# Attention schedule: where the next unit's row maxima start in the first full segment, and the lift wait carried across segments

A Trainium2 kernel in raw Bass, reviewed for correctness before it was run.

## The reference

~~~python
import numpy as np
import jax
import jax.numpy as jnp
def _softmax(x, axis=-1):
    return jax.nn.softmax(x, axis=axis)
def _gelu(x):
    return jax.nn.gelu(x, approximate=True)
def _silu(x):
    return jax.nn.silu(x)
def _sigmoid(x):
    return jax.nn.sigmoid(x)
def _layernorm(x, axis=-1, eps=1e-05):
    m = jnp.mean(x, axis=axis, keepdims=True)
    v = jnp.var(x, axis=axis, keepdims=True)
    return (x - m) / jnp.sqrt(v + eps)
def _scatter_add(tgt, idx, src, axis=0):
    return tgt.at[idx].add(src)
def _segment_sum(src, seg, n):
    return jax.ops.segment_sum(src, seg, n)
kernel_name = 'mk_recurrent_d2_jaxref_r4_5af280'
def setup_inputs(seed: int=0):
    np.random.seed(seed)
    _w = jnp.asarray
    def _L0_attn_setup():
        import jax, jax.numpy as jnp
        import numpy as np
        D_MODEL = 256
        N_HEADS = 16
        D_HEAD = D_MODEL // N_HEADS
        SEQ = 1024
        BATCH = 1
        key = jax.random.key(seed)
        kx, kq, kk, kv, ko = jax.random.split(key, 5)
        scale = (1.0 / D_MODEL) ** 0.5
        return {'x': jax.random.normal(kx, (BATCH, SEQ, D_MODEL), dtype=jnp.float32), 'W_Q': jax.random.normal(kq, (D_MODEL, D_MODEL), dtype=jnp.float32) * scale, 'W_K': jax.random.normal(kk, (D_MODEL, D_MODEL), dtype=jnp.float32) * scale, 'W_V': jax.random.normal(kv, (D_MODEL, D_MODEL), dtype=jnp.float32) * scale, 'W_o': jax.random.normal(ko, (D_MODEL, D_MODEL), dtype=jnp.float32) * scale}
    _L0_attn_in = _L0_attn_setup()
    def _L0_ffn_setup():
        import jax, jax.numpy as jnp
        import numpy as np
        E, D, F = (8, 256, 1024)
        LN_EPS = 1e-05
        key = jax.random.key(seed)
        k = jax.random.split(key, 8)
        x = jax.random.normal(k[0], (4, 512, D), jnp.float32)
        centroids = jax.random.normal(k[1], (E, D), jnp.float32) * 0.1
        ln_g = jnp.ones((E, D), jnp.float32)
        ln_b = jnp.zeros((E, D), jnp.float32)
        w1 = jax.random.normal(k[2], (E, F, D), jnp.float32) * (1.0 / np.sqrt(D))
        b1 = jnp.zeros((E, F), jnp.float32)
        w2 = jax.random.normal(k[3], (E, D, F), jnp.float32) * (1.0 / np.sqrt(F))
        b2 = jnp.zeros((E, D), jnp.float32)
        return {'input_features': x, 'centroids': centroids, 'ln_g': ln_g, 'ln_b': ln_b, 'w1': w1, 'b1': b1, 'w2': w2, 'b2': b2}
    _L0_ffn_in = _L0_ffn_setup()
    def _L1_attn_setup():
        import jax, jax.numpy as jnp
        import numpy as np
        ROPE_THETA = 10000.0
        N_HEAD = 16
        def _rope(x, theta):
            T, D = (x.shape[-2], x.shape[-1])
            pos = jnp.arange(T, dtype=jnp.float32)
            inv_freq = 1.0 / theta ** (jnp.arange(0, D, 2, dtype=jnp.float32) / D)
            freqs = pos[:, None] * inv_freq[None, :]
            cos = jnp.cos(freqs).astype(x.dtype)[None, None]
            sin = jnp.sin(freqs).astype(x.dtype)[None, None]
            x_even = x[..., ::2]
            x_odd = x[..., 1::2]
            rot = jnp.stack((x_even * cos - x_odd * sin, x_even * sin + x_odd * cos), axis=-1)
            return rot.reshape(x.shape)
        key = jax.random.key(seed)
        ks = jax.random.split(key, 5)
        B, T, E = (4, 512, 256)
        s = 0.02
        return {'x': jax.random.normal(ks[0], (B, T, E), jnp.float32), 'Wqkv': jax.random.normal(ks[1], (E, 3 * E), jnp.float32) * s, 'bqkv': jax.random.normal(ks[2], (3 * E,), jnp.float32) * s, 'Wproj': jax.random.normal(ks[3], (E, E), jnp.float32) * s, 'bproj': jax.random.normal(ks[4], (E,), jnp.float32) * s}
    _L1_attn_in = _L1_attn_setup()
    def _L1_ffn_setup():
        import jax, jax.numpy as jnp
        import numpy as np
        B, S, H, I, E, K = (4, 512, 256, 256, 8, 2)
        LIMIT = 7.0
        ALPHA = 1.702
        EPS = 1e-05
        key = jax.random.key(seed)
        ks = jax.random.split(key, 5)
        x = jax.random.normal(ks[0], (B, S, H), dtype=jnp.float32)
        norm_weight = jnp.ones((H,), dtype=jnp.float32)
        gate_weight = (jax.random.normal(ks[1], (E, H), dtype=jnp.float32) / np.sqrt(H)).astype(jnp.bfloat16)
        gate_bias = jnp.zeros((E,), dtype=jnp.bfloat16)
        mlp1_weight = (jax.random.normal(ks[2], (E, 2 * I, H), dtype=jnp.float32) / np.sqrt(H)).astype(jnp.bfloat16)
        mlp1_bias = jnp.zeros((E, 2 * I), dtype=jnp.bfloat16)
        mlp2_weight = (jax.random.normal(ks[3], (E, H, I), dtype=jnp.float32) / np.sqrt(I)).astype(jnp.bfloat16)
        mlp2_bias = jnp.zeros((E, H), dtype=jnp.bfloat16)
        return {'x': x, 'norm_weight': norm_weight, 'gate_weight': gate_weight, 'gate_bias': gate_bias, 'mlp1_weight': mlp1_weight, 'mlp1_bias': mlp1_bias, 'mlp2_weight': mlp2_weight, 'mlp2_bias': mlp2_bias}
    _L1_ffn_in = _L1_ffn_setup()
    _d = {'L0_attn_x': _L0_attn_in['x'], 'L0_attn_W_Q': _L0_attn_in['W_Q'], 'L0_attn_W_K': _L0_attn_in['W_K'], 'L0_attn_W_V': _L0_attn_in['W_V'], 'L0_attn_W_o': _L0_attn_in['W_o'], 'L0_ffn_centroids': _L0_ffn_in['centroids'], 'L0_ffn_ln_g': _L0_ffn_in['ln_g'], 'L0_ffn_ln_b': _L0_ffn_in['ln_b'], 'L0_ffn_w1': _L0_ffn_in['w1'], 'L0_ffn_b1': _L0_ffn_in['b1'], 'L0_ffn_w2': _L0_ffn_in['w2'], 'L0_ffn_b2': _L0_ffn_in['b2'], 'L1_attn_Wqkv': _L1_attn_in['Wqkv'], 'L1_attn_bqkv': _L1_attn_in['bqkv'], 'L1_attn_Wproj': _L1_attn_in['Wproj'], 'L1_attn_bproj': _L1_attn_in['bproj'], 'L1_ffn_norm_weight': _L1_ffn_in['norm_weight'], 'L1_ffn_gate_weight': _L1_ffn_in['gate_weight'], 'L1_ffn_gate_bias': _L1_ffn_in['gate_bias'], 'L1_ffn_mlp1_weight': _L1_ffn_in['mlp1_weight'], 'L1_ffn_mlp1_bias': _L1_ffn_in['mlp1_bias'], 'L1_ffn_mlp2_weight': _L1_ffn_in['mlp2_weight'], 'L1_ffn_mlp2_bias': _L1_ffn_in['mlp2_bias']}
    _x0 = _d['L0_attn_x']
    _d['L0_attn_x'] = jax.random.normal(jax.random.fold_in(jax.random.key(seed), 1), (2, 2048, 256), dtype=_x0.dtype)
    del _x0
    return _d
def reference(L0_attn_x, L0_attn_W_Q, L0_attn_W_K, L0_attn_W_V, L0_attn_W_o, L0_ffn_centroids, L0_ffn_ln_g, L0_ffn_ln_b, L0_ffn_w1, L0_ffn_b1, L0_ffn_w2, L0_ffn_b2, L1_attn_Wqkv, L1_attn_bqkv, L1_attn_Wproj, L1_attn_bproj, L1_ffn_norm_weight, L1_ffn_gate_weight, L1_ffn_gate_bias, L1_ffn_mlp1_weight, L1_ffn_mlp1_bias, L1_ffn_mlp2_weight, L1_ffn_mlp2_bias):
    def _L0_attn_ref(x, W_Q, W_K, W_V, W_o):
        import jax, jax.numpy as jnp
        import numpy as np
        D_MODEL = 256
        N_HEADS = 16
        D_HEAD = D_MODEL // N_HEADS
        SEQ = 1024
        BATCH = 1
        B, S, _ = x.shape
        def heads(w):
            return (x @ w).reshape(B, S, N_HEADS, D_HEAD).transpose(0, 2, 1, 3)
        Q, K, V = (heads(W_Q), heads(W_K), heads(W_V))
        scores = jnp.einsum('bhqd,bhkd->bhqk', Q, K) / D_HEAD ** 0.5
        causal = jnp.triu(jnp.full((S, S), -jnp.inf, dtype=scores.dtype), k=1)
        scores = scores + causal
        probs = jax.nn.softmax(scores, axis=-1)
        out = jnp.einsum('bhqk,bhkd->bhqd', probs, V)
        out = out.transpose(0, 2, 1, 3).reshape(B, S, D_MODEL)
        return out @ W_o
    def _L0_ffn_ref(input_features, centroids, ln_g, ln_b, w1, b1, w2, b2):
        import jax, jax.numpy as jnp
        import numpy as np
        E, D, F = (8, 256, 1024)
        LN_EPS = 1e-05
        x = input_features.reshape(-1, D)
        aff = jax.lax.stop_gradient(x) @ centroids.T
        assign = jnp.argmax(aff, axis=1)
        onehot = jax.nn.one_hot(assign, E, dtype=x.dtype)
        mu = jnp.mean(x, axis=-1, keepdims=True)
        var = jnp.mean((x - mu) ** 2, axis=-1, keepdims=True)
        xhat = (x - mu) * jax.lax.rsqrt(var + LN_EPS)
        xn = xhat[None, :, :] * ln_g[:, None, :] + ln_b[:, None, :]
        h = jax.nn.relu(jnp.einsum('etd,efd->etf', xn, w1) + b1[:, None, :])
        y = x[None, :, :] + jnp.einsum('etf,edf->etd', h, w2) + b2[:, None, :]
        alpha = jax.nn.sigmoid(x @ centroids.T)
        a = alpha.T[:, :, None]
        gated = a * y + (1.0 - a) * x[None, :, :]
        out = jnp.einsum('te,etd->td', onehot, gated)
        return out.reshape(input_features.shape)
    def _L1_attn_ref(x, Wqkv, bqkv, Wproj, bproj):
        import jax, jax.numpy as jnp
        import numpy as np
        ROPE_THETA = 10000.0
        N_HEAD = 16
        def _rope(x, theta):
            T, D = (x.shape[-2], x.shape[-1])
            pos = jnp.arange(T, dtype=jnp.float32)
            inv_freq = 1.0 / theta ** (jnp.arange(0, D, 2, dtype=jnp.float32) / D)
            freqs = pos[:, None] * inv_freq[None, :]
            cos = jnp.cos(freqs).astype(x.dtype)[None, None]
            sin = jnp.sin(freqs).astype(x.dtype)[None, None]
            x_even = x[..., ::2]
            x_odd = x[..., 1::2]
            rot = jnp.stack((x_even * cos - x_odd * sin, x_even * sin + x_odd * cos), axis=-1)
            return rot.reshape(x.shape)
        B, T, E = x.shape
        H = N_HEAD
        D = E // H
        qkv = x @ Wqkv + bqkv
        q, k, v = jnp.split(qkv, 3, axis=-1)
        q = q.reshape(B, T, H, D).transpose(0, 2, 1, 3)
        k = k.reshape(B, T, H, D).transpose(0, 2, 1, 3)
        v = v.reshape(B, T, H, D).transpose(0, 2, 1, 3)
        q = _rope(q, ROPE_THETA)
        k = _rope(k, ROPE_THETA)
        scores = jnp.einsum('bhqd,bhkd->bhqk', q, k) * D ** (-0.5)
        causal = jnp.tril(jnp.ones((T, T), dtype=bool))
        scores = jnp.where(causal[None, None], scores, -jnp.inf)
        weights = jax.nn.softmax(scores, axis=-1)
        out = jnp.einsum('bhqk,bhkd->bhqd', weights, v)
        out = out.transpose(0, 2, 1, 3).reshape(B, T, E)
        return out @ Wproj + bproj
    def _L1_ffn_ref(x, norm_weight, gate_weight, gate_bias, mlp1_weight, mlp1_bias, mlp2_weight, mlp2_bias):
        import jax, jax.numpy as jnp
        import numpy as np
        B, S, H, I, E, K = (4, 512, 256, 256, 8, 2)
        LIMIT = 7.0
        ALPHA = 1.702
        EPS = 1e-05
        xc = x.astype(jnp.bfloat16)
        xf = xc.astype(jnp.float32)
        rms = jnp.mean(xf * xf, axis=-1, keepdims=True)
        normed = (xf * jax.lax.rsqrt(rms + EPS) * norm_weight).astype(jnp.bfloat16)
        nf = normed.astype(jnp.float32)
        logits = (jnp.einsum('bsh,eh->bse', nf, gate_weight.astype(jnp.float32)) + gate_bias.astype(jnp.float32)).astype(jnp.bfloat16).astype(jnp.float32)
        scores, idx = jax.lax.top_k(logits, K)
        w = jax.nn.softmax(scores, axis=-1)
        combine = jnp.sum(jax.nn.one_hot(idx, E, dtype=jnp.float32) * w[..., None], axis=-2)
        p1 = jnp.einsum('bsh,eoh->bseo', nf, mlp1_weight.astype(jnp.float32)) + mlp1_bias.astype(jnp.float32)
        g = jnp.minimum(p1[..., 0::2], LIMIT)
        lin = jnp.clip(p1[..., 1::2], -LIMIT, LIMIT)
        act = g * jax.nn.sigmoid(ALPHA * g) * (lin + 1.0)
        p2 = jnp.einsum('bsei,ehi->bseh', act, mlp2_weight.astype(jnp.float32)) + mlp2_bias.astype(jnp.float32)
        combined = jnp.einsum('bseh,bse->bsh', p2, combine)
        out = (xc + combined.astype(jnp.bfloat16)).astype(x.dtype)
        return out
    x = L0_attn_x
    xn = _layernorm(x, axis=-1)
    s = _L0_attn_ref(xn, L0_attn_W_Q, L0_attn_W_K, L0_attn_W_V, L0_attn_W_o)
    g = _silu(_L0_ffn_ref(xn, L0_ffn_centroids, L0_ffn_ln_g, L0_ffn_ln_b, L0_ffn_w1, L0_ffn_b1, L0_ffn_w2, L0_ffn_b2))
    x = x + s * g
    xn = _layernorm(x, axis=-1)
    s = _L1_attn_ref(xn, L1_attn_Wqkv, L1_attn_bqkv, L1_attn_Wproj, L1_attn_bproj)
    g = _silu(_L1_ffn_ref(xn, L1_ffn_norm_weight, L1_ffn_gate_weight, L1_ffn_gate_bias, L1_ffn_mlp1_weight, L1_ffn_mlp1_bias, L1_ffn_mlp2_weight, L1_ffn_mlp2_bias))
    x = x + s * g
    return x
_drawn_inputs = setup_inputs
def setup_inputs(seed=0):
    import zlib
    import numpy as np
    out = dict(_drawn_inputs(seed))
    spreads = {'L0_ffn_ln_g': (1.0, 0.6),
     'L0_ffn_ln_b': (0.0, 0.8),
     'L0_ffn_b1': (0.0, 0.8),
     'L0_ffn_b2': (0.0, 0.8),
     'L1_ffn_norm_weight': (1.0, 0.6),
     'L1_ffn_gate_bias': (0.0, 0.8),
     'L1_ffn_mlp1_bias': (0.0, 0.8),
     'L1_ffn_mlp2_bias': (0.0, 2.0)}
    factors = {'L1_attn_Wqkv': 8.0,
     'L1_attn_bqkv': 8.0,
     'L1_attn_Wproj': 7.272,
     'L1_attn_bproj': 12.747,
     'L1_ffn_gate_weight': 6.13,
     'L1_ffn_mlp1_weight': 5.711,
     'L1_ffn_mlp2_weight': 5.409}
    for name, (base, spread) in spreads.items():
        noise = np.random.default_rng([zlib.crc32(name.encode()), seed]).standard_normal(out[name].shape)
        drawn = base * np.exp(spread * noise) if base else spread * noise
        out[name] = jnp.asarray(drawn.astype(out[name].dtype))
    for name, factor in factors.items():
        out[name] = (out[name] * factor).astype(out[name].dtype)
    return out
~~~

## The kernel before

This version deadlocked:

~~~text
DeadlockException: Deadlock detected!
simulate(): machine quiescent with 52 timeline(s) still parked — deadlock:
  core 0 I-11995: parked on SemWait { wait: SyncWait { sync_type: semaphore, id: 116, ant_name: Some("s0_rowscores"), wait_mode: sem_ge_imm, wait_value: Some(163), wait_reg: None }, receive_overhead_ns: 7 }
  core 0 I-11997: parked on DeviceAcquire { device: Engine { engine: DVE, component: WAIT_STAGE }, role: OTHER, parts: DeviceParts { mask: 65535, mode: 0 } }
  core 0 I-11999: parked on DeviceAcquire { device: Engine { engine: DVE, component: WAIT_STAGE }, role: OTHER, parts: DeviceParts { mask: 65535, mode: 0 } }
  core 0 I-12001: parked on DeviceAcquire { device: Engine { engine: DVE, component: WAIT_STAGE }, role: OTHER, parts: DeviceParts { mask: 65535, mode: 0 } }
  core 0 I-12003: parked on DeviceAcquire { device: Engine { engine: DVE, component: WAIT_STAGE }, role: OTHER, parts: DeviceParts { mask: 65535, mode: 0 } }
  core 0 I-12005: parked on DeviceAcquire { device: Engine { engine: DVE, component: WAIT_STAGE }, role: OTHER, parts: DeviceParts { mask: 65535, mode: 0 } }
  core 0 I-12007: parked on DeviceAcquire { device: Engine { engine: DVE, component: WAIT_STAGE }, role: OTHER, parts: DeviceParts { mask: 65535, mode: 0 } }
  core 0 I-12009: parked on DeviceAcquire { device: Engine { engine: DVE, component: WAIT_STAGE }, role: OTHER, parts: DeviceParts { mask: 65535, mode: 0 } }
[cut]
~~~

Parts that the change does not touch are left out, as marked.

~~~python
from contextlib import ExitStack
import numpy as np
import concourse.bass as bass
from concourse import mybir
F32 = mybir.dt.float32
BF16 = mybir.dt.bfloat16
I32 = mybir.dt.int32
U32 = mybir.dt.uint32
ALU = mybir.AluOpType
ACT = mybir.ActivationFunctionType
AX = mybir.AxisListType
P = 128
D = 256
KD = D // P
H = 16
DH = D // H
HG = 4
NG = H // HG
GW = HG * DH
S = 2048
NB = 2
TS = S // P
NT = NB * TS
NU = NG * NB
NE = 8
F0 = 1024
F1 = 256
EPS = 1e-5
SLOT0 = 40
SLOT1 = 72
CH = 512
CT = CH // P
NC = S // CH
NPART = 6
KR = NPART * DH
MR = 2
BIG = -1.0e30
C_ID, C_UP, C_MQ, C_MK, C_ONE, C_K128, C_SLOT, C_PICK = 0, 128, 256, 384, 512, 640, 704, 784
C_COLS = 792
def constant_table():
# ... lines 41 to 49 left out
    t[:, C_PICK:C_PICK + NE] = NE - np.arange(NE)
    return t
def rotary_tables():
    inv = np.float32(1.0) / np.float32(10000.0) ** (np.arange(0, DH, 2, dtype=np.float32) / np.float32(DH))
    f = np.arange(S, dtype=np.float32)[:, None] * inv[None, :].astype(np.float32)
    lay = lambda a: np.ascontiguousarray(a.reshape(TS, P, DH // 2).transpose(1, 0, 2).reshape(P, -1))
    return lay(np.cos(f).astype(np.float32)), lay(np.sin(f).astype(np.float32))
class Core:
    def __init__(self, nc, stack):
        self.nc, self.stack, self.held = nc, stack, []
    def sb(self, name, shape, dt=F32, stack=None):
        return (stack or self.stack).enter_context(self.nc.sbuf_tensor(name, shape, dt))
    def ps(self, name, cols, dt=F32, stack=None):
        return (stack or self.stack).enter_context(self.nc.psum_tensor(name, [P, cols], dt))
    def sem(self, name):
        return self.stack.enter_context(self.nc.semaphore(name))
    def phase_sem(self, name):
        self.held.append(self.nc.alloc_semaphore(name))
        return self.held[-1]
    def end_phase(self):
        self.nc.clear_and_free_semaphores(self.held)
        self.held = []
        self.nc.all_engine_barrier()
    def dram(self, name, shape, dt=F32):
        return self.nc.dram_tensor(name, shape, dt).ap()
def bc(ap, axis, n):
    ap = ap.unsqueeze(axis)
    shape = list(ap.shape)
    shape[axis] = n
    return ap.to_broadcast(shape)
def load_constants(core, T):
    nc = core.nc
# ... lines 82 to 102 left out
def merge_stats(dve, bs, mean, dif, var, merged, call):
# ... lines 104 to 110 left out
    dve.wait_ge(merged, 6 * call + 6)
    return dve.scalar_tensor_tensor(var, dif, 0.25, var, ALU.mult, ALU.add)
def norm_project(core, T, L, x_dram, w_dram, X):
    nc = core.nc
    W3 = 3 * D
    NQ = 4
    TQ = NT // NQ
    NPAIR = NT // 2
    with ExitStack() as st:
# ... lines 120 to 155 left out
        if L:
# ... lines 157 to 172 left out
            squared = sem("squared")
        def pairs(eng, lo, hi, body):
            with eng.Fori(0, (hi - lo) // 2) as j:
                for v in range(2):
                    body(2 * j + (lo + v), v)
        def pipelined(eng, far, ahead, behind, upcoming, over):
            upcoming(0)
            for p in range(far):
                ahead(p, p, 0)
            for q in range(NQ):
                lo, hi = NPAIR // NQ * q, NPAIR // NQ * (q + 1)
                def body(p, v):
                    ahead(p + far, (v + far) % 2, q)
                    behind(p, v, q)
                pairs(eng, lo, hi - 2, body)
                if q + 1 < NQ:
                    upcoming(q + 1)
# ... lines 190 to 435 left out
def scores_of_layer1(core, T):
    nc = core.nc
    G = 4
    NGR = NT // G
# ... lines 440 to 520 left out
def route(core, T, L):
    nc = core.nc
    NCH = L + 1
    NV = NCH * NT
    NS = (SLOT1 if L else SLOT0) + 2
    with ExitStack() as st:
# ... lines 527 to 557 left out
        with nc.Block() as block:
            @block.vector
            def _(dve):
# ... lines 561 to 597 left out
                then(dve.tensor_reduce(eidf[:, :], past[:, :, :], AX.X, ALU.add))
                then(dve.tensor_scalar(eidf[:, :], eidf[:, :], float(NE - 1), None, ALU.min))
                dve.tensor_copy(T.eid[:, 0:NS], eidf[:, :])
                then(dve.tensor_tensor(where[:, :, :], src[:, :, :], tot[:, :, :], ALU.subtract))
# ... lines 602 to 642 left out
def experts0(core, T):
    nc = core.nc
    with ExitStack() as st:
# ... lines 646 to 648 left out
        FC = F0 // P
# ... lines 650 to 677 left out
        NS = SLOT0
# ... lines 679 to 796 left out
def experts1(core, T):
    nc = core.nc
    with ExitStack() as st:
# ... lines 800 to 802 left out
        W = 2 * F1
        NPT = 3
        NP = SLOT1 // 2
        KF = F1 // P
# ... lines 807 to 847 left out
        pair_of = lambda ap, n: ap[n] if isinstance(n, int) else ap[bass.ds(n, 1)].rearrange("n p s d -> (n p) s d")
        def over_pairs(eng, lo, hi, body):
            with eng.Fori(0, (hi - lo) // 2) as q:
                for v in range(2):
                    body(2 * q + (lo + v), (lo + v) % 2)
        def uses(n, u):
            return 8 * (n - u)
        with nc.Block() as block:
            @block.sync
# ... lines 857 to 878 left out
            def _(dve):
                dve.sem_inc(clipped, 1)
                pair = psP[:, :].rearrange("p (s f) -> p s f", s=2)
                def activate(n, u):
# ... lines 883 to 885 left out
                    dve.wait_ge(hidden, n + 3)
                    dve.tensor_scalar(g[:, :, :], pair[:, :, 0:F1], 7.0, None, ALU.min).then_inc(g_ready, 1)
                    dve.tensor_scalar(lin[:, :, :], pair[:, :, F1:W], 7.0, -7.0, ALU.min, ALU.max)\
                        .then_inc(clipped, 1)
                    dve.wait_ge(sig_ready, n + 1)
# ... lines 891 to 901 left out
            def _(act):
# ... lines 903 to 931 left out
                copy_a(0)
                def body(n, u):
                    copy_x(n + 2, u)
                    sigmoid(n + 1)
                    copy_y(n - 1, 1 - u)
                    copy_a(n)
                    store_y(n - 1, 1 - u)
                over_pairs(act, 1, NP - 1, body)
                copy_y(NP - 2, 0)
                copy_a(NP - 1)
# ... lines 942 to 945 left out
            def _(pe):
# ... lines 947 to 1000 left out
                turn_a(0, 0)
                def body(n, u):
                    layer1(n + 1, 1 - u)
                    turn_x(n + 2, u)
                    layer2(n - 1, 1 - u)
                    turn_a(n, u)
                over_pairs(pe, 1, NP - 1, body)
                layer2(NP - 2, 0)
                turn_a(NP - 1, 1)
                layer2(NP - 1, 1)
        core.end_phase()
def combine(core, T, L, O, x_dram, w_dram, out_dram):
    nc = core.nc
    NPAIR = NT // 2
    with ExitStack() as st:
# ... lines 1016 to 1021 left out
        RY = 4
# ... lines 1023 to 1054 left out
        uses = lambda p, v: 8 * (p - v)
        def over_pairs(eng, body):
            with eng.Fori(0, NPAIR // RY - 1) as j:
                for v in range(RY):
                    body(RY * j + v, v, RY)
            for p in range(NPAIR - RY, NPAIR):
                body(p, p % RY, NPAIR - 1 - p)
        with nc.Block() as block:
            @block.sync
            def _(sp):
# ... lines 1065 to 1069 left out
                def load(p, w4):
# ... lines 1071 to 1073 left out
                    sp.dma_start(xn[w4][:, :, :], pair(T.xn_dram, p)).then_inc(x_in[w4], 16)
                def body(p, w4, left):
                    v = w4 % 2
                    sp.wait_ge(added, p + RY + 1)
# ... lines 1078 to 1080 left out
                for p in range(RY):
                    load(p, p)
                over_pairs(sp, body)
                for v in range(2):
                    sp.wait_ge(out[v], 16 * (NPAIR // 2 + 1))
# ... lines 1086 to 1097 left out
            def _(dve):
# ... lines 1099 to 1101 left out
                NSTEP = 3 if L else 2
# ... lines 1103 to 1134 left out
                def finish(p, w4):
# ... lines 1136 to 1146 left out
                        dve.tensor_tensor(s1[v][:, :, :], scores, g[v][:, :, :], ALU.mult).then_inc(biased, 1)
                        dve.wait_ge(biased, p + 3)
                    dve.wait_ge(out[v], uses(p, v) + 16)
                    dve.tensor_tensor(r[v][:, :, :], s1[v][:, :, :], x[w4][:, :, :], ALU.add).then_inc(added, 1)
                def body(p, w4, left):
                    v = w4 % 2
                    if left >= 1:
                        mix(p + 1, (w4 + 1) % RY)
                    finish(p, w4)
                if L == 0:
                    dve.wait_ge(alpha_ok, 1)
                    dve.tensor_scalar(be[:, :], al[:, :], -1.0, 1.0, ALU.mult, ALU.add).then_inc(alpha_ok, 1)
                    dve.wait_ge(alpha_ok, 2)
                else:
                    dve.wait_ge(w_in, 32)
                mix(0, 0)
                over_pairs(dve, body)
            @block.scalar
            def _(act):
                act.sem_inc(oT_ready, 2)
                act.sem_inc(gated, 2)
                if L == 0:
                    act.activation(al[:, :], T.top[:, 0, :], ACT.Sigmoid).then_inc(alpha_ok, 1)
                act.activation(warm[:, :], T.cst[:, C_ONE:C_ONE + 1], ACT.Silu)
                def stage(p, v):
                    act.wait_ge(turned, p + 1)
                    src = O[:, :, :, :].rearrange("p g t c -> p g (t c)")[:, :, bass.ds(p * (2 * GW), 2 * GW)]
                    act.activation(os_[v][:, :, :].rearrange("p t (g c) -> p g t c", g=NG),
                                   src.rearrange("p g (t c) -> p g t c", t=2), ACT.Copy).then_inc(staged, 1)
                def ahead(p, v):
                    act.wait_ge(turned, p + 3)
                    act.wait_ge(product, p + 1)
                    act.copy(oT[v][:, :, :].rearrange("p t d -> p (t d)"), psT[v][:, :]).then_inc(oT_ready, 1)
                    act.wait_ge(mixed, p + RY + 1)
                    act.wait_ge(added, p + RY - 1)
                    act.activation(g[v][:, :, :], fo[v][:, :, :], ACT.Silu).then_inc(gated, 1)
                def body(p, w4, left):
                    v = w4 % 2
                    if left >= 2:
                        stage(p + 2, v)
                    if left >= 1:
                        ahead(p + 1, 1 - v)
                stage(0, 0)
                stage(1, 1)
                ahead(0, 0)
                over_pairs(act, body)
            @block.tensor
            def _(pe):
                pe.sem_inc(turned, 2)
                pe.sem_inc(product, 2)
                pe.wait_ge(w_in, 32 if L else 16)
                def turn(p, v):
                    pe.wait_ge(staged, p + 1)
                    pe.wait_ge(oT_ready, p + 1)
                    for t in range(2):
                        for k in range(KD):
                            c = (t * KD + k) * P
                            m = pe.transpose(psT[v][:, c:c + P], os_[v][:, t, k * P:k * P + P], T.idf)
                    m.then_inc(turned, 1)
                def body(p, w4, left):
                    v = w4 % 2
                    if left >= 1:
                        turn(p + 1, 1 - v)
                    pe.wait_ge(oT_ready, p + 3)
                    pe.wait_ge(biased, p + 1)
                    for t in range(2):
                        for k in range(KD):
                            m = pe.matmul(psS[v][:, t * D:t * D + D], oT[v][:, t, k * P:k * P + P], w[:, k, :],
                                          start=(k == 0), stop=(k == KD - 1))
                    m.then_inc(product, 1)
                turn(0, 0)
                over_pairs(pe, body)
        core.end_phase()
def unit_maxima():
    return [(c, i4, h, kc) for c in range(NC) for i4 in range(CT) for h in range(HG) for kc in range(c + 1)]
def piece_tiles(c, i4, h, kc):
    return min(CT, CT * (c - kc) + i4 + 1)
PIECES = unit_maxima()
NPIECE = len(PIECES)
NSCORE = sum(CT * (c + 1) * HG for c in range(NC))
NGROUP = NSCORE // HG
AHEAD = [n for n in range(NPIECE) if sum(piece_tiles(*p) for p in PIECES[:n]) >= HG * 58][0]
RING = 3
PSTRIDE = -(-NPIECE // RING) * RING
piece_count = lambda k: PSTRIDE - NPIECE + 1 if k == NPIECE - 1 else 1
def chunk_end(c):
    return sum(p[0] <= c for p in PIECES)
def group_number(c, j):
    return CT * c * (c + 1) // 2 + j
def maxima_steps(which, lo, hi):
    out = []
    for n in range(lo, hi):
        out.append(("max", which) + (n,) + PIECES[n])
        if n + 1 == chunk_end(PIECES[n][0]):
            out.append(("negate", which, PIECES[n][0]))
    return out
def attention_plan(kind):
    turns = [("turn", 1, b % 2, b // 2 % HG, b // (2 * HG)) for b in range(4 * HG)]
    if kind == "first":
        early, late = turns[:2 * HG], turns[2 * HG:]
        pieces = maxima_steps(1, 0, chunk_end(0))
        every = len(pieces) // len(late)
        for n, s in enumerate(pieces):
            early.append(s)
            if n % every == 0 and late:
                early.append(late.pop(0))
        return early + late + [("lift", 1, 0, 0), ("lift", 1, 0, 1)]
    scores = [("score", 0, c, j, h) for c in range(NC) for j in range(CT * (c + 1)) for h in range(HG)]
    tiles = [min(CT, CT * (s[2] + 1) - s[3]) for s in scores]
    at = [sum(tiles[:n]) for n in range(NSCORE + 1)]
    beside = [[] for _ in scores]
    def spread(steps, lo, hi):
        weight = [piece_tiles(*s[3:]) if s[0] == "max" else 0 if s[0] == "negate" else 1 for s in steps]
        total, gone = sum(weight), 0
        for s, w in zip(steps, weight):
            where = lo + (hi - lo) * gone / total
            slot = max(n for n in range(NSCORE) if at[n] <= where)
            beside[slot].append(s)
            if s[0] == "negate":
                beside[slot + 3].append(("lift", s[1], s[2], 0))
                beside[slot + 5].append(("lift", s[1], s[2], 1))
            gone += w
    if kind == "head":
        for c in range(1, NC):
            begin = lambda c: HG * CT * c * (c + 1) // 2
            spread(maxima_steps(0, chunk_end(c - 1), chunk_end(c)), at[begin(c - 1)], at[begin(c) - 6])
    else:
        spread(maxima_steps(0, AHEAD, NPIECE), 0, HG * 70)
    if kind != "tail":
        spread(turns, HG * 3, HG * 64)
        spread(maxima_steps(1, 0, AHEAD), HG * 71, HG * 133)
    places = [(), (3,), (1, 3), (1, 3, 3), (1, 3, 3, 4), (0, 1, 3, 3, 4), (0, 1, 2, 3, 3, 4)]
    plan = []
    for n in range(0, NSCORE, HG):
        _, _, c, j, _ = scores[n]
        others = [x for b in beside[n:n + HG] for x in b]
        place = places[len(others)] if len(others) < len(places) else \
            [(HG + 1) * k // len(others) for k in range(len(others))]
        for h in range(HG):
            plan.append(scores[n + h])
            plan += [x for x, p in zip(others, place) if p == h]
        if j:
            plan.append(("value", 0, c, j - 1))
        elif c:
            plan += [("value", 0, c - 1, CT * c - 1), ("take", 0, c - 1)]
        elif kind != "head":
            plan += [("value", -1, NC - 1, CT * NC - 1), ("take", -1, NC - 1)]
        plan += [x for x, p in zip(others, place) if p == HG]
        if j == 2 and (c or kind != "head"):
            plan.append(("finish", 0, c - 1) if c else ("finish", -1, NC - 1))
    if kind == "tail":
        plan += [("value", 0, NC - 1, CT * NC - 1), ("take", 0, NC - 1), ("finish", 0, NC - 1)]
    return plan
class Plan:
    def __init__(self, kind):
        self.steps, self.bank = [], 0
        self.last_use = {}
        for s in attention_plan(kind):
            self.steps.append((s, self.bank))
            if s[0] == "turn":
                self.last_use["turn", s[4]] = self.bank
            if s[0] == "lift":
                self.last_use["lift", s[1], s[2]] = self.bank
            self.bank += s[0] in ("turn", "lift", "finish")
def attention(core, T, L, O):
    nc = core.nc
    first, head, body, tail = (Plan(k) for k in ("first", "head", "body", "tail"))
    with ExitStack() as st:
        sb = lambda n, s, d=F32: core.sb(f"s{L}_{n}", s, d, st)
        ps = lambda n, c, d=F32: core.ps(f"s{L}_{n}", c, d, st)
        sem = lambda n: core.phase_sem(f"s{L}_{n}")
        raw = [sb(f"raw{u}", [P, TS, 3 * GW]) for u in range(2)]
        rest = sb("rest", [P, TS, GW])
        qst = sb("qst", [P, TS, HG, NPART, DH], BF16)
        kst = sb("kst", [P, TS, HG, KR + MR], BF16)
        va = [sb(f"va{u}", [P, TS, HG, 32]) for u in range(2)]
        qT = [sb(f"qT{u}", [P, HG, S], BF16) for u in range(2)]
        kT = [sb(f"kT{u}", [P, HG, S], BF16) for u in range(2)]
        NPB = 8
        pr = [sb(f"pr{i}", [P, CH]) for i in range(NPB)]
        piece = sb("piece", [P, CT, HG, NC])
        nm = sb("nm", [P, CT, HG])
        nmp = sb("nmp", [P, CT, HG, MR], BF16)
        osb = sb("osb", [P, CH])
        rcp = sb("rcp", [P, CT, HG])
        psM = [ps(f"psM{i}", CH) for i in range(RING)]
        psS = [ps(f"psS{i}", CH) for i in range(RING)]
        psV = ps("psV", CH)
        psX = ps("psX", 512)
        psXb = psX[:, :].bitcast(BF16)
        loaded = [sem(f"loaded{u}") for u in range(2)]
        pad_ok = sem("pad_ok")
        passed = sem("passed")
        split = sem("split")
        parts_ready = sem("parts_ready")
        staged = sem("staged")
        stacks_used = sem("stacks_used")
        bank_full = sem("bank_full")
        bank_free = sem("bank_free")
        rowscores = sem("rowscores")
        reduced = sem("reduced")
        row_max = sem("row_max")
        max_split = sem("max_split")
        scored = sem("scored")
        exped = sem("exped")
        valued = sem("valued")
        taken = sem("taken")
        rcp_ok = sem("rcp_ok")
        scattered = sem("scattered")
        O2 = O[:, :, :, :].rearrange("p n t c -> p (n t c)")
        qd = T.qkv.rearrange("n p t c -> n p (t c)")
        def segments(eng, emit):
            emit(first, -1, 1, 0, None)
            emit(head, 0, 0, first.bank, first)
            base = first.bank + head.bank
            with eng.Fori(0, NU // 2 - 1) as i:
                emit(body, 2 * i + 1, 1, 2 * body.bank * i + base, head)
                emit(body, 2 * i + 2, 0, 2 * body.bank * i + base + body.bank, body)
            emit(tail, NU - 1, 1, base + (NU - 2) * body.bank, body)
        def lifted(plan, before, c, bank0):
            if ("lift", 0, c) in plan.last_use:
                return bank0 + plan.last_use["lift", 0, c] + 2
            return bank0 - (before.bank - before.last_use["lift", 1, c]) + 2
        for c in range(NC):
            key = ("lift", 1, c)
            if key in head.last_use:
                assert head.bank - head.last_use[key] == body.bank - body.last_use[key]
        def first_col(c, j):
            return max(0, j - CT * c) * P
        def split_unit(eng, u, m, passed=None):
            q = raw[u][:, :, 0:GW].rearrange("p t (h d) -> p t h d", h=HG)
            k = raw[u][:, :, GW:2 * GW].rearrange("p t (h d) -> p t h d", h=HG)
            r = rest[:, :, :].rearrange("p t (h d) -> p t h d", h=HG)
            Q = lambda s: qst[:, :, :, s, :]
            K = lambda s: kst[:, :, :, s * DH:(s + 1) * DH]
            done = [0]
            def then(ins):
                done[0] += 1
                ins.then_inc(split, 1)
                eng.wait_ge(split, 8 * m + done[0])
                if passed is not None:
                    eng.sem_inc(passed, 1)
            then(eng.tensor_copy(Q(0), q))
            eng.tensor_copy(Q(1), Q(0))
            eng.tensor_copy(Q(3), Q(0))
            then(eng.tensor_tensor(r, q, Q(0), ALU.subtract))
            then(eng.tensor_copy(Q(2), r))
            eng.tensor_copy(Q(4), Q(2))
            then(eng.tensor_tensor(Q(5), r, Q(2), ALU.subtract))
            then(eng.tensor_copy(K(0), k))
            eng.tensor_copy(K(2), K(0))
            eng.tensor_copy(K(5), K(0))
            then(eng.tensor_tensor(r, k, K(0), ALU.subtract))
            then(eng.tensor_copy(K(1), r))
            eng.tensor_copy(K(4), K(1))
            then(eng.tensor_tensor(K(3), r, K(1), ALU.subtract))
        with nc.Block() as block:
            @block.sync
            def _(sp):
                for m in range(2):
                    sp.wait_ge(staged, m + 1)
                    sp.dma_start(raw[m][:, :, :].rearrange("p t c -> p (t c)"), qd[m]).then_inc(loaded[m], 16)
                with sp.Fori(1, NU // 2) as i:
                    for u in range(2):
                        m = 2 * i + u
                        sp.wait_ge(staged, m + 1)
                        sp.dma_start(raw[u][:, :, :].rearrange("p t c -> p (t c)"),
                                     qd[bass.ds(m, 1)].rearrange("n p c -> (n p) c")).then_inc(loaded[u], 16)
            @block.gpsimd
            def _(pool):
                pool.sem_inc(staged, 2)
                for u in range(2):
                    pool.memset(va[u][:, :, :, DH:32], 0.0).then_inc(pad_ok, 1)
                pool.memset(kst[:, :, :, KR:KR + MR], 1.0).then_inc(pad_ok, 1)
                pool.wait_ge(pad_ok, 3)
                for u in range(2):
                    pool.memset(va[u][:, :, :, DH:DH + 1], 1.0).then_inc(pad_ok, 1)
                pool.wait_ge(pad_ok, 5)
                def stage(i):
                    for u in range(2):
                        m = 2 * i + u
                        pool.wait_ge(loaded[u], 16 * i + 16)
                        pool.wait_ge(stacks_used, m + 1)
                        pool.sem_inc(passed, 1)
                        if isinstance(i, int) and u == 0:
                            pool.wait_ge(parts_ready, 1)
                            pool.tensor_copy(va[u][:, :, :, 0:DH],
                                             raw[u][:, :, 2 * GW:3 * GW].rearrange("p t (h d) -> p t h d", h=HG))\
                                .then_inc(staged, 1)
                            continue
                        split_unit(pool, u, m, passed)
                        pool.sem_inc(parts_ready, 1)
                        free = 2 if isinstance(i, int) else NGROUP * (2 * (i - 1) + u + 1) + 2
                        pool.wait_ge(valued, free)
                        pool.sem_inc(passed, 1)
                        pool.tensor_copy(va[u][:, :, :, 0:DH],
                                         raw[u][:, :, 2 * GW:3 * GW].rearrange("p t (h d) -> p t h d", h=HG))\
                            .then_inc(staged, 1)
                stage(0)
                if L:
                    scatter(T, L, pool, scattered)
                else:
                    pool.dma_start(T.sorted_dram[1].rearrange("(s p) d -> p s d", p=P),
                                   bc(T.zero[:, 0:D // 2].bitcast(BF16), 1, SLOT1 + 2)).then_inc(T.cleared[1], 16)
                with pool.Fori(1, NU // 2) as i:
                    stage(i)
                if L:
                    pool.wait_ge(scattered, 16 * 2 * NT)
            @block.tensor
            def _(pe):
                pe.sem_inc(stacks_used, 1)
                pe.sem_inc(valued, 2)
                pe.wait_ge(pad_ok, 5)
                def emit(plan, n, u, bank0, before):
                    for step, bank in plan.steps:
                        kind, which = step[0], step[1]
                        par = (u + which) % 2
                        m = n + which
                        if kind == "turn":
                            _, _, isk, h, lo = step
                            if (isk, h, lo) == (0, 0, 0):
                                pe.wait_ge(parts_ready, m + 1)
                            pe.wait_ge(bank_free, bank0 + bank + 1)
                            rows = KR + MR if isk else KR
                            for t in range(8):
                                src = kst[:, 8 * lo + t, h, :] if isk else \
                                    qst[:, 8 * lo + t, h, :, :].rearrange("p s d -> p (s d)")
                                x = pe.transpose(psXb[0:rows, t * P:t * P + P], src, T.idb[:, :])
                            x.then_inc(bank_full, 1)
                            if bank == plan.last_use["turn", 1]:
                                pe.wait_ge(bank_full, bank0 + bank + 1)
                                pe.sem_inc(stacks_used, 1)
                        elif kind == "max":
                            _, _, k, c, i4, h, kc = step
                            for lo in range(2):
                                if which and k == chunk_end(2 * lo - 1) and ("turn", lo) in plan.last_use \
                                        and plan.last_use["turn", lo] < bank:
                                    pe.wait_ge(bank_free, bank0 + plan.last_use["turn", lo] + 2)
                            pe.wait_ge(reduced, PSTRIDE * m + k + 1)
                            i = CT * c + i4
                            w = P * piece_tiles(c, i4, h, kc)
                            x = pe.matmul(psM[k % RING][:, 0:w], qT[par][0:KR, h, i * P:i * P + P],
                                          kT[par][0:KR, h, kc * CH:kc * CH + w], start=True, stop=(kc < c))
                            if kc == c:
                                x = pe.matmul(psM[k % RING][:, w - P:w], T.idb[:, :], T.mqb[:, :],
                                              start=False, stop=True)
                            x.then_inc(rowscores, piece_count(k))
                        elif kind == "lift":
                            _, _, c, pair = step
                            if pair == 0:
                                pe.wait_ge(max_split, NC * m + c + 1)
                            pe.wait_ge(bank_free, bank0 + bank + 1)
                            for hh in range(2):
                                for i4 in range(CT):
                                    x = pe.transpose(psXb[KR:KR + MR, hh * CH + i4 * P:hh * CH + i4 * P + P],
                                                     nmp[:, i4, 2 * pair + hh, :], T.idb[:, :])
                            x.then_inc(bank_full, 1)
                        elif kind == "score":
                            _, _, c, j, h = step
                            k = HG * group_number(c, j) + h
                            if j == 0 and h == 0:
                                pe.wait_ge(bank_free, lifted(plan, before, c, bank0))
                            pe.wait_ge(exped, NSCORE * m + (k + 1 if k else RING))
                            dst = psS[k % RING]
# ... lines 1511 to 1518 left out
                            x.then_inc(scored, 1)
                        elif kind == "value":
                            _, _, c, j = step
                            g = group_number(c, j)
                            pe.wait_ge(exped, NSCORE * m + HG * (g + 1) + RING)
                            if j == 0:
                                pe.wait_ge(taken, NC * m + c + 1)
                                if c == 0:
                                    pe.wait_ge(staged, m + 3)
# ... lines 1528 to 1532 left out
                            x.then_inc(valued, 1)
                        elif kind == "finish":
                            _, _, c = step
                            pe.wait_ge(taken, NC * m + c + 2)
                            pe.wait_ge(bank_free, bank0 + bank + 1)
                            for i4 in range(CT):
                                x = pe.transpose(psX[:, i4 * P:i4 * P + P], osb[:, i4 * P:i4 * P + P], T.idf)
# ... lines 1540 to 1542 left out
            def _(act):
                act.sem_inc(exped, RING)
                def emit(plan, n, u, bank0, before):
                    for step, bank in plan.steps:
                        kind, which = step[0], step[1]
                        par = (u + which) % 2
                        m = n + which
                        if kind == "turn":
                            _, _, isk, h, lo = step
                            act.wait_ge(bank_full, bank0 + bank + 1)
                            rows = KR + MR if isk else KR
                            dst = kT[par] if isk else qT[par]
                            act.copy(dst[0:rows, h, lo * 1024:lo * 1024 + 1024], psXb[0:rows, 0:1024])\
                                .then_inc(bank_free, 1)
                        elif kind == "score":
                            _, _, c, j, h = step
                            g = group_number(c, j)
# ... lines 1560 to 1568 left out
            def _(dve):
# ... lines 1570 to 1574 left out
                dve.sem_inc(parts_ready, 1)
                def emit(plan, n, u, bank0, before):
                    for step, bank in plan.steps:
                        kind, which = step[0], step[1]
                        par = (u + which) % 2
                        m = n + which
                        if kind == "max":
                            _, _, k, c, i4, h, kc = step
                            dve.wait_ge(rowscores, PSTRIDE * m + k + 1)
                            w = P * piece_tiles(c, i4, h, kc)
                            dve.tensor_reduce(piece[:, i4, h, kc:kc + 1], psM[k % RING][:, 0:w], AX.X, ALU.max,
                                              negate=True).then_inc(reduced, piece_count(k))
                        elif kind == "negate":
                            _, _, c = step
                            g = NC * m + c
                            dve.wait_ge(reduced, PSTRIDE * m + chunk_end(c) + RING)
                            dve.tensor_reduce(nm[:, :, :], piece[:, :, :, 0:c + 1], AX.X, ALU.min)\
                                .then_inc(row_max, 1)
                            dve.wait_ge(row_max, 2 * g + 1)
                            dve.tensor_copy(nmp[:, :, :, 0], nm[:, :, :]).then_inc(row_max, 1)
                            dve.wait_ge(row_max, 2 * g + 2)
                            dve.tensor_tensor(nmp[:, :, :, 1], nm[:, :, :], nmp[:, :, :, 0], ALU.subtract)\
                                .then_inc(max_split, 1)
                        elif kind == "lift":
                            _, _, c, pair = step
                            dve.wait_ge(bank_full, bank0 + bank + 1)
                            dve.tensor_copy(qT[par][KR:KR + MR, 2 * pair:2 * pair + 2, c * CH:c * CH + CH],
                                            psXb[KR:KR + MR, :].rearrange("p (h q) -> p h q", h=2))\
                                .then_inc(bank_free, 1)
                        elif kind == "take":
                            _, _, c = step
                            dve.wait_ge(valued, NGROUP * m + group_number(c, CT * (c + 1)) + 2)
                            dve.tensor_copy(osb[:, :], psV[:, :]).then_inc(taken, 1)
                        elif kind == "finish":
                            _, _, c = step
                            dve.wait_ge(bank_full, bank0 + bank + 1)
                            view = psX[:, :].rearrange("p (t h w) -> p t h w", t=CT, h=HG)
                            dve.reciprocal(rcp[:, :, :], view[:, :, :, DH]).then_inc(rcp_ok, 1)
                            dve.wait_ge(rcp_ok, NC * m + c + 1)
                            dst = O2[:, bass.ds(m * (TS * GW) + c * CT * GW, CT * GW)]
                            dve.tensor_tensor(dst.rearrange("p (t h d) -> p t h d", t=CT, h=HG),
# ... lines 1616 to 1619 left out
def build(nc, ins, out):
    with ExitStack() as stack:
# ... lines 1622 to 1651 left out
        with ExitStack() as st:
            O = core.sb("O0", [P, NG, NT, GW], F32, st)
            attention(core, T, 0, O)
            combine(core, T, 0, O, ins["x"], ins["wo0"], x1_dram)
        with ExitStack() as st:
# ... lines 1657 to 1663 left out
            O = core.sb("O1", [P, NG, NT, GW], F32, st)
# ... lines 1665 to 1667 left out
def kernel(**inputs):
# ... lines 1669 to 1673 left out
    def grouped(q, k, v):
        parts = [_np.reshape(m, m.shape[:-1] + (NG, GW)) for m in (q, k, v)]
        return _np.ascontiguousarray(_np.stack(parts, axis=-2).reshape(q.shape[:-1] + (3 * D,)))
    wq1 = a["L1_attn_Wqkv"]
    bq1 = a["L1_attn_bqkv"]
# ... lines 1679 to 1707 left out
    for name, v in arrays.items():
        v = _np.ascontiguousarray(v)
        feed["in_" + name] = v
        ins[name] = nc.dram_tensor("in_" + name, v.shape, _mybir.dt.from_np(v.dtype), kind="ExternalInput").ap()
    out = nc.dram_tensor("out", (NT * P, D), _mybir.dt.from_np(_np.dtype("float32")), kind="ExternalOutput").ap()
    build(nc, ins, out)
    r = _run(nc, [feed], core_ids=[0])
    return r.results[0]["out"].reshape(NB, S, D)
~~~

## The change

Attention walks a static plan in which the row-maximum pieces of the next unit are interleaved with the scores of the current one. In the "head" segment the current unit still has most of its own maxima to compute, so the next unit's maxima now start at `HG * 79`, after them. "body" keeps the earlier start at `HG * 71`. The lifts of the next unit then sit at different bank distances in head and body, so the wait shared by the loop's first body takes the later of the two positions instead of asserting that they are equal.

~~~diff
--- before.py
+++ after.py
@@ -1273,9 +1273,9 @@
     else:
         spread(maxima_steps(0, AHEAD, NPIECE), 0, HG * 70)
     if kind != "tail":
         spread(turns, HG * 3, HG * 64)
-        spread(maxima_steps(1, 0, AHEAD), HG * 71, HG * 133)
+        spread(maxima_steps(1, 0, AHEAD), HG * (79 if kind == "head" else 71), HG * 133)
     places = [(), (3,), (1, 3), (1, 3, 3), (1, 3, 3, 4), (0, 1, 3, 3, 4), (0, 1, 2, 3, 3, 4)]
     plan = []
     for n in range(0, NSCORE, HG):
         _, _, c, j, _ = scores[n]
@@ -1365,13 +1365,10 @@
             emit(tail, NU - 1, 1, base + (NU - 2) * body.bank, body)
         def lifted(plan, before, c, bank0):
             if ("lift", 0, c) in plan.last_use:
                 return bank0 + plan.last_use["lift", 0, c] + 2
-            return bank0 - (before.bank - before.last_use["lift", 1, c]) + 2
-        for c in range(NC):
-            key = ("lift", 1, c)
-            if key in head.last_use:
-                assert head.bank - head.last_use[key] == body.bank - body.last_use[key]
+            plans = (head, body) if before is head else (before,)
+            return bank0 - min(x.bank - x.last_use["lift", 1, c] for x in plans) + 2
         def first_col(c, j):
             return max(0, j - CT * c) * P
         def split_unit(eng, u, m, passed=None):
             q = raw[u][:, :, 0:GW].rearrange("p t (h d) -> p t h d", h=HG)
~~~

## The check

The check is the build for the chip, then a run in the instruction-level simulator with its race detector on. The run must end, and the outputs must be finite and agree with the reference within bounds. The ways it can end:

A. it passes
B. a data race: two accesses to the same memory (SBUF, PSUM or DRAM) that nothing orders, a PSUM bank conflict among them
C. a semaphore race: a wait that different increments can meet, or an increment or clear that is not ordered with a wait and can change what the wait sees
D. deadlock or hang: instructions wait on each other for ever, whether the build finds the cycle, the simulator stops, or the run times out
E. NaN or inf turns up in an output or on the way
F. wrong values: finite, but they differ from the reference by more than the check allows
G. a read of memory that was never written or still holds another tile's data, or an access out of bounds
H. the build refuses the kernel: no space, an operand or instruction that the hardware rules do not allow, or a check of the builder such as low-precision accumulation
I. the chip stops the program with an error

## The review, before the run

**The old stop.** There are 160 pieces and `PSTRIDE` is 162. `max(1,0)` on PE waits for `reduced >= 163`. With RING = 3 as the starting credit (implied by the `negate` wait), pieces 0 to 158 give 162 and piece 159 adds 3, so piece 159 must come earlier in the plan. Score weights reach 40, 144, 312 and 544 at the chunk ends. The old head started unit 1 at 284 (slot 83), while unit 0's chunk 3 ran over 144 to 304 (slot 90). PE waited on `reduced` and DVE on `rowscores >= 163`, which matches the report.

**New head order.** Unit 0's last piece lands before 304, its `negate` at slot 90 and its lifts at 93 and 95. Chunk 3 scores begin at slot 96. Unit 1 starts at 316, slot 97. So piece 159, `negate(0,3)` and both lifts all precede `max(1,0)`.

**Body and tail order.** AHEAD is 76 (weight 235).
- `negate(0,2)` is at slot 23 with lifts at 26 and 28, before the scores at 48.
- `negate(0,3)` is at where = 280, slot 82, with lifts at 85 and 87, before slot 96.
- Next-unit pieces start at 284, slot 83, after piece 159 and its `negate`. The head's inversion does not occur here.
- The tail has only the first spread.

**`lifted`, the place deserving least trust.** Head has 29 banks: 16 turns, 10 lifts, 3 finishes. Its `negate(1,0)` is at 352.8, slot 106, so the lifts (109, 111) follow the finish in group 104; the distance is 3. Body has 28 banks. Its `negate(1,0)` is at slot 99 and the second lift is in group 104 before that finish; the distance is 4. Chunk 1 has distance 1 in both.

`min` gives 3, so the loop's first body waits for bank `bank0 - 3`. After head that is the lift itself. After a body it is the finish just behind the lift. Both are already issued, so the wait is sufficient and reachable. The second body and the tail follow body and use 4. Head follows `first`, which needs only chunk 0, distance 1.

**PSUM `psX`.** Each turn, lift and finish waits for `bank_free >= bank0 + bank + 1`. ACT and DVE increments are therefore serialised by PE, and no wait can be met by alternative increments. Segment bases still use `first.bank + head.bank`, so the moved lifts do not disturb the count.

**PSUM `psM`.** `k % RING` with a stride of 162 and the triple increment on piece 159 keeps each reuse behind the reduction of the previous holder.

**`piece`, `nm`, `nmp`.** DVE writes `piece` in plan order, and `negate` waits on `reduced` and `row_max`. Each pair of lifts precedes the next `negate`. DVE has waited on `bank_full` by then, so PE has finished reading `nmp`. The 28 pieces of chunk 2 done ahead stay in `piece` until the next segment resumes at k = 76, and nothing else writes it.

**`qT`, `kT`.** Turns end near weight 241, before 316. PE waits for them at k = 0 and k = 48. In `first`, the lifts' `bank_free` waits cover the second half. Lifts write rows 96 and 97 only, in columns of a later chunk or on the other parity.

**Other semaphores.** `exped` advances 160 per unit plus 3, `valued` 40 plus 2, `taken` 4 per unit. Each wait points to an earlier plan step. Pool's `stacks_used` and `valued` waits refer to turns or values already emitted, so there is no cycle through staging. No loop trip count changes.

**Build and numerics.** The largest slot index is far below 160, so `beside[slot + 5]` stays in range. No operand, shape or dtype changes. The maxima and biases are the same values computed in another order. The remaining doubt is code past the old stopping point, much of it not visible here; the visible `combine` waits look consistent.

Chances: A 0.86, B 0.04, C 0.02, D 0.03, E 0.01, F 0.02, G 0.01, H 0.01, I 0.00.

Forecast: A

## The result

The version passed the check.

## Why

**What decides it.** The earlier run stopped with DVE parked on `s0_rowscores` at 163. With `PSTRIDE` = 162 that value is `max(1, 0)` in head, for the unit with m = 1. The printed log is cut, so PE's line is not shown; its half follows from the code. In the old plan `max(1, 0)` falls at weight `HG * 71` = 284, slot 83. Unit 0's chunk 3 pieces are spread over 144 to 304, and the last of them, number 159, falls at slot 88. So `max(1, 0)` stands before piece 159 in both engines' order. PE waits there with `pe.wait_ge(reduced, PSTRIDE * m + k + 1)`, which is 163. Short of piece 159 the count is at most 3 + 159 = 162, taking the starting credit of `RING`. That missing increment comes from reducing a piece whose matmul PE reaches only later.

**The new head.** `HG * 79` = 316 falls at slot 97. Piece 159 is at slot 88, `negate(0,3)` at 90, its lifts at 93 and 95, and chunk 3's scores begin at 96. Piece 159 adds `piece_count` = 3, so `reduced` can reach 165 before PE asks for 163.

**`piece`, a second reason for the order.** `max(1, 0)` writes `piece[:, 0, 0, 0:1]`, which `negate(0,3)` reads through `piece[:, :, :, 0:c + 1]`. Both are DVE instructions, and their plan order, with the `row_max` wait behind the `negate`, decides which value is read. By count, a start at `HG * 74` would still fall at slot 86 and stall. A start at `HG * 75` would fall at slot 88, behind piece 159 but ahead of the `negate`. The semaphores would then be met, while unit 0's maxima were partly replaced by unit 1's. From `HG * 76` on, the plan order holds. None of these variants was run.

**Body keeps 71.** There unit 0's maxima resume at `AHEAD` = 76 and end at `HG * 70` = 280. `negate(0,3)` is at slot 82 and the next unit starts at slot 83, a margin of one slot.

**`psM`.** `psM` is indexed by `k % RING` and `k` restarts at 0 in each unit, so the next unit's piece 0 takes bank 0, last held by piece 159. Its wait of 163 can be met only after that piece is reduced.

**`lifted`.** Moving the start puts both lifts of `(1, 0)` behind the finish in group 104. Head's distance becomes 3 (29 banks, index 26); body's stays 4. The old assertion demanded equal distances, so by count it would have refused the build (not run). The `min` gives `bank0 - 3`: the lift itself after head, the finish just behind it after a body.

This wait also has cover. Later in the same segment PE issues both lifts of `(1, 1)`, each behind `pe.wait_ge(bank_free, bank0 + bank + 1)`. With a starting credit of 1, which the `+ 2` in `lifted` implies, the `(1, 0)` lifts are consumed before PE passes that point. Even distance 4 would therefore have been ordered after head.

**Not settled.** The initial increments of `reduced` and `bank_free` are in lines left out. The pass shows that the rest of head, body, tail, `combine` and layer 1 run to the end with agreeing outputs. It does not separate the two edits, since no run has only one of them.

## On a chip

No run on a chip is shown. The Trainium skill, page "PSUM — Partial Sum Buffer", says that two engines in one bank and quadrant at once raise an error instead of stalling, so on a chip `psM` and `psX` rest on the `reduced`, `rowscores`, `bank_free` and `bank_full` waits in the code under real engine timing. Whether the later start in head costs time is not shown either.

## The review in hindsight

The review was right. The step that decided it was placing both events on one scale: "Unit 0's last piece lands before 304, its `negate` at slot 90 and its lifts at 93 and 95", against "Unit 1 starts at 316, slot 97". It then repeated the count for body, where the margin is a single slot, and did not assume that what repaired head held there too.

It also worked out the distances 3 and 4 and checked both predecessors of the loop's first body, which closed the second edit.

One point is weaker than it could be. It calls `lifted` the place deserving least trust, yet PE's own waits before the two `(1, 1)` lifts already order the `(1, 0)` lifts. The tighter place was the order of `max(1, 0)` against `negate(0,3)` over `piece`, where no wait stops a start placed behind piece 159 but ahead of the `negate`. The review establishes that order but does not say that the maxima themselves, and not only progress, depend on it.

## What to carry to other kernels

When one counter serves successive units, is numbered unit by unit (as `PSTRIDE * m + k` is here), and two engines walk the same static plan, check that no step of the next unit that adds to that counter stands before the last such step of the current one; here that order caused the stop. Place both on the same scale with numbers, separately for each kind of segment. Then look for buffers shared by the units where program order decides which value is read, since a start that satisfies the semaphores can still fall ahead of the last read. When a step moves past another user of a counted resource, recompute every wait that measures distance back from a segment's end, for each segment that can come before.
